# Two graph attention layers with routed mixture-of-experts feed-forward layers over 6,250 nodes

A Trainium2 kernel in raw Bass, and a series of changes to it. Each change is traced through the code, then its result is given.

The kernel runs in phases (`setup`, `project`, `experts`, `attention`, `finish`), each built of one or more `nc.Block()`s in which every engine has its own instruction stream and only semaphores order one engine against another. `project` walks 49 node tiles in 7 trips of 7, computes attention projections or routing scores, and, when routed, scatters each node's row into per-expert regions of `K.XS`; blank rows close each region. `experts` then takes pairs of 256-row tiles, loads weights when the expert changes, and multiplies on the tensor engine with results passing through PSUM. Buffers are reused through `lift` and `freed`, which give each reuse semaphore a head start of one. Semaphores not marked `software` come from two banks that alternate from phase to phase, and the sync engine of each phase clears those of the phase before with `K.clear_last(sp)`.

## The inputs

The reference program's inputs, by name, type and shape:

~~~text
x: float32 [6250, 256]
src: int32 [100000]
dst: int32 [100000]
L0_gnn_weight: float32 [256, 256]
L0_gnn_attn_l: float32 [4, 64]
L0_gnn_attn_r: float32 [4, 64]
L0_ffn_router_w1: float32 [256, 128]
L0_ffn_router_b1: float32 [128]
L0_ffn_router_w2: float32 [128, 6]
L0_ffn_router_b2: float32 [6]
L0_ffn_expert_w1: float32 [6, 256, 256]
L0_ffn_expert_b1: float32 [6, 256]
L0_ffn_expert_w2: float32 [6, 256, 256]
L0_ffn_expert_b2: float32 [6, 256]
L0_ffn_expert_w3: float32 [6, 256, 256]
L0_ffn_expert_b3: float32 [6, 256]
L1_gnn_W: float32 [256, 256]
L1_gnn_att_src: float32 [4, 64]
L1_gnn_att_dst: float32 [4, 64]
L1_gnn_bias: float32 [256]
L1_ffn_Wg: float32 [256, 8]
L1_ffn_bg: float32 [8]
L1_ffn_W1: float32 [8, 256, 1024]
L1_ffn_b1: float32 [8, 1024]
L1_ffn_W2: float32 [8, 1024, 256]
L1_ffn_b2: float32 [8, 256]
~~~

## The kernel

This version passes the check below. Parts that the changes do not touch are left out, as marked.

~~~python
import concourse.bass as bass
from concourse import mybir
from contextlib import ExitStack
F32 = mybir.dt.float32
I32 = mybir.dt.int32
F32R = mybir.dt.float32r
BF16 = mybir.dt.bfloat16
ALU = mybir.AluOpType
ACT = mybir.ActivationFunctionType
AX = mybir.AxisListType
P = 128
NODES, DIM = 6250, 256
EDGES = 100000
HEADS, CH = 4, 64
TILES = -(-NODES // P)
TAIL = NODES - (TILES - 1) * P
BODY = 7
TRIPS = TILES // BODY
assert TRIPS * BODY == TILES
KC = DIM // P
EPS = 1e-5
MT = 256
SUB = MT // P
E0, H0, R0 = 6, 256, 128
E1, H1 = 8, 1024
WIDE = DIM + 1
NODEROWS = TILES * P
MAXT = -(-NODES // MT)
CAP = (MAXT + 1) * MT
NT = (2 * NODES) // MT + E1 + 2
BLANK = max(E0, E1) * CAP
DUMP = BLANK + MT
YDUMP = 2 * NODEROWS
CHUNKS = (6, 6, 5)
OFFS = (0, 6 * P, 12 * P)
SE = sum(CHUNKS) * P
GRAN = 32
NGRAN = EDGES // GRAN
EROWS = 125
ECOLS = EDGES // EROWS
GPR = ECOLS // GRAN
SEG = SE // GRAN
MAXSTEPS = -(-NGRAN // SEG)
HUGE = 1.0e30
class Shared:
    pass
def lift(eng, sems):
    for s in sems:
        eng.sem_inc(s, 1)
def freed(eng, sem, n):
    eng.wait_ge(sem, n + 1)
class Chain:
    def __init__(self, eng, sem, base=0):
        self.eng, self.sem, self.base, self.n = eng, sem, base, 0
    def mark(self, ins):
        self.n += 1
        ins.then_inc(self.sem, 1)
    def settle(self):
        self.eng.wait_ge(self.sem, self.base + self.n)
    def link(self, ins):
        self.mark(ins)
        self.settle()
def gnn_moe(nc, out, x, src, dst, L0_gnn_weight, L0_gnn_attn_l, L0_gnn_attn_r, L0_ffn_router_w1, L0_ffn_router_b1, L0_ffn_router_w2, L0_ffn_router_b2, L0_ffn_expert_w1, L0_ffn_expert_b1, L0_ffn_expert_w2, L0_ffn_expert_b2, L0_ffn_expert_w3, L0_ffn_expert_b3, L1_gnn_W, L1_gnn_att_src, L1_gnn_att_dst, L1_gnn_bias, L1_ffn_Wg, L1_ffn_bg, L1_ffn_W1, L1_ffn_b1, L1_ffn_W2, L1_ffn_b2, upto=99):
    with ExitStack() as whole:
        K = Shared()
        K.nc = nc
        def tools(stack, tag):
            def sb(name, shape, dt=F32):
                return stack.enter_context(nc.sbuf_tensor(f"{tag}_{name}", shape, dt))
            def pb(name, shape, dt=F32):
                return stack.enter_context(nc.psum_tensor(f"{tag}_{name}", shape, dt))
# ... lines 72 to 75 left out
            def sem(name, software=False):
                if software:
                    return whole.enter_context(nc.semaphore(f"{tag}_{name}"))
                if len(used) == len(bank):
                    bank.append(whole.enter_context(nc.semaphore(f"phase{(K.phase - 1) % 2}_{len(bank)}")))
                used.append(bank[len(used)])
                return used[-1]
            return sb, pb, sem
        def clear_last(eng):
            for s in K.last_used:
                eng.sem_clear(s)
# ... lines 87 to 90 left out
        def dram(name, shape, dt=F32):
            return nc.dram_tensor(name, shape, dt, kind="Internal").ap()
# ... lines 93 to 137 left out
def setup(K, src, dst):
    nc = K.nc
    with ExitStack() as stack:
# ... lines 141 to 153 left out
        with nc.Block() as block:
            @block.gpsimd
            def _(gp):
                for n, (t, pat) in enumerate(((K.iota, [[1, 512]]), (K.pid, [[1, 1]]))):
                    nc.gpsimd.iota(t[:, :], pattern=pat, base=0, channel_multiplier=n,
                                   allow_small_or_imprecise_dtypes=True).then_inc(made, 1)
                nc.gpsimd.memset(K.ident[:, :], 0.0).then_inc(made, 1)
                nc.gpsimd.memset(K.ones[:, :], 1.0).then_inc(made, 1)
                gp.wait_ge(made, 4)
                nc.gpsimd.affine_select(out=K.ident[:, :], in_=K.ident[:, :], compare_op=ALU.not_equal, fill=1.0,
                                        base=0, pattern=[[-1, P]], channel_multiplier=1).then_inc(made, 1)
                nc.gpsimd.affine_select(out=K.tri[:, :], in_=K.ones[:, :], compare_op=ALU.is_gt, fill=0.0,
                                        base=0, pattern=[[1, P]], channel_multiplier=-1).then_inc(made, 1)
            @block.vector
            def _(v):
# ... lines 169 to 194 left out
            def _(sp):
                sp.dma_start(dload[:, :], dst.rearrange("(p e) -> p e", p=EROWS)).then_inc(dst_in, 16)
                full = (TILES - 1) * P
                sp.wait_ge(ready, 6)
                for t, s in ((K.dstI, dst), (K.srcI, src)):
                    sp.dma_start(t[:, 0:TILES - 1], s[0:full].rearrange("(t p) -> p t", p=P),
                                 allow_slow_non_contiguous=True).then_inc(loaded, 16)
                    sp.dma_start(t[0:TAIL, TILES - 1:TILES], s[full:NODES].rearrange("(p o) -> p o", o=1)).then_inc(loaded, 16)
                sp.wait_ge(loaded, 16 * 4)
                K.clear_last(sp)
            @block.scalar
            def _(act):
                act.dma_start(K.SRCP[0:EDGES].rearrange("(p e) -> p e", p=EROWS),
                              src.rearrange("(p e) -> p e", p=EROWS)).then_inc(stored, 16)
                act.wait_ge(ready, 6)
                act.dma_start(K.SRCP[EDGES:EDGES + SE].rearrange("(p e) -> p e", p=P), padi[:, :]).then_inc(stored, 16)
                act.dma_start(K.DSTP[EDGES:EDGES + SE].rearrange("(p e) -> p e", p=P), padf[:, :]).then_inc(stored, 16)
                for k in range(2):
                    a = k * NODEROWS + NODES
                    act.dma_start(K.YS[a:(k + 1) * NODEROWS, :], zero[0:NODEROWS - NODES, :]).then_inc(stored, 16)
                act.wait_ge(ready, 18)
                act.dma_start(K.DSTP[0:EDGES].rearrange("(p e) -> p e", p=EROWS), dflt[:, :]).then_inc(stored, 16)
                act.wait_ge(ready, 20)
                for k in range(2):
                    act.dma_start(K.GR[k, :].rearrange("(p g) -> p g", p=EROWS), rng[:, k, :]).then_inc(stored, 16)
                act.wait_ge(stored, 16 * 8)
class EdgeRanges:
# ... lines 222 to 238 left out
    def load(self, gp):
        K = self.K
        gp.dma_start(self.lo[:, :], K.GR[0:1, :].rearrange("o g -> (o g)").partition_broadcast(TILES)).then_inc(self.ranges_in, 16)
        gp.dma_start(self.hi[:, :], K.GR[1:2, :].rearrange("o g -> (o g)").partition_broadcast(TILES)).then_inc(self.ranges_in, 16)
        K.nc.gpsimd.iota(self.idx[:, :], pattern=[[1, NGRAN]], base=0, channel_multiplier=0,
                         allow_small_or_imprecise_dtypes=True).then_inc(self.index_made, 1)
    def turn(self, gp):
        K = self.K
# ... lines 247 to 272 left out
    def table(self, v):
        nc, K = self.K.nc, self.K
        row, inc = self.row, self.inc
        ch = Chain(v, self.step, 13)
        v.wait_ge(self.row_in, 16)
        ch.link(nc.vector.tensor_tensor_scan(inc[0:1, :], K.onesf[0:1, 0:TILES], row[0:1, :, 1], 0.0, ALU.mult, ALU.add))
        ch.mark(nc.vector.tensor_scalar(K.ET[0:1, :, 0], row[0:1, :, 0], float(GRAN), None, ALU.mult))
        ch.mark(nc.vector.tensor_copy(K.ET[0:1, :, 1], row[0:1, :, 1]))
        ch.mark(nc.vector.tensor_tensor(K.ET[0:1, :, 2], inc[0:1, :], row[0:1, :, 1], ALU.subtract))
def project(K, tag, pre, x=None, gat_weights=None, router=None, gate=None):
    nc = K.nc
    with ExitStack() as stack:
# ... lines 285 to 289 left out
        NC = DIM + 8 if gat_weights else (E0 if router else E1)
# ... lines 291 to 297 left out
        w = sb("w", [P, KC, R0 if router else NC])
        if gat_weights:
            att = sb("att", [P, 2, DIM])
            prod = sb("prod", [P, 2, DIM])
        else:
            bias = sb("bias", [P, NC])
            E = NC
            Y = sb("Y", [P, TILES, WIDE])
            token = sb("token", [P, TILES])
            pad = sb("pad", [P, 2, SUB, WIDE])
            lg = sb("lg", [P, BODY, E])
            p = sb("p", [P, BODY, E])
            c = [sb(f"c{k}", [P, BODY, E]) for k in range(2)]
            M = [sb(f"M{k}", [P, BODY, E]) for k in range(2)]
            r = sb("r", [P, BODY, 1])
            rev = sb("rev", [P, E])
            region = sb("region", [P, E])
            Mb = sb("Mb", [P, BODY, E], BF16)
            before = sb("before", [P, E], BF16)
# ... lines 317 to 363 left out
        masks = sem("masks")
        ranks = sem("ranks")
        slots_ready = sem("slots_ready")
        moved = sem("moved")
        sent = [sem(f"sent{k}", software=True) for k in range(2)] if routed else None
        count_in = sem("count_in")
        pad_made = sem("pad_made")
        ends_ready = sem("ends_ready")
        padded = sem("padded")
        lifts = (rows_used, o_ready, pT_ready, y_kept, pO_ready, yT_ready, rh_ready, og_free)
        if routed:
            cnt = sb("cnt", [P, E])
            kt = sb("kt", [P, MAXT])
            cmp = sb("cmp", [P, E, MAXT])
            nt = sb("nt", [P, E])
# ... lines 379 to 387 left out
        def tables(ch):
            V = nc.vector
            v = ch.eng
            WT = K.WT
            v.sem_inc(count_in, 1)
            V.tensor_tensor(WT[:, :, 1:2], WT[:, :, 1:2], WT[:, :, 0:1], ALU.subtract).then_inc(exp_in, 1)
            ch.mark(V.tensor_scalar(kt[:, :], K.iota[:, 0:MAXT], float(MT), None, ALU.mult))
            ch.mark(V.tensor_scalar(tj[:, :], K.iota[:, 0:NT], float(MT), None, ALU.mult))
            v.wait_ge(ranks, TRIPS + 1)
            ch.link(V.tensor_copy(cnt[:, :], pr[:, 0:E]))
            V.tensor_tensor(K.PADS[:, 0:E], cnt[:, :], region[:, :], ALU.add).then_inc(ends_ready, 1)
            ch.link(V.tensor_tensor(cmp[:, :, :], cnt[:, :].rearrange("p (e o) -> p e o", o=1).to_broadcast([P, E, MAXT]),
                                    kt[:, :].rearrange("p (o k) -> p o k", o=1).to_broadcast([P, E, MAXT]), ALU.is_gt))
            ch.link(V.tensor_reduce(nt[:, :].rearrange("p (e o) -> p e o", o=1), cmp[:, :, :], AX.X, ALU.add))
            ch.mark(V.tensor_scalar(skip[:, :], nt[:, :], -float(MT), float(CAP), ALU.mult, ALU.add))
            ch.link(V.tensor_tensor_scan(end[:, :], K.onesf[:, 0:E], nt[:, :], 0.0, ALU.mult, ALU.add))
            ch.mark(V.tensor_scalar(c2[:, 1:NT], K.iota[:, 1:NT], 2.0, end[:, E - 1:E], ALU.mult, ALU.is_lt))
            ch.mark(V.tensor_scalar(ended[:, :], end[:, :], end[:, E - 1:E], None, ALU.is_lt))
            ch.link(V.tensor_tensor(cj[:, :, :], end[:, :].rearrange("p (o e) -> p o e", o=1).to_broadcast([P, NT, E]),
# ... lines 407 to 420 left out
            for at, less in ((2, -1.0), (4, 0.0)):
                ch.mark(V.tensor_tensor_scan(te[:, :, at + 1], K.onesf[:, 0:NT], te[:, :, at], less, ALU.mult, ALU.add))
            ch.settle()
            ch.mark(V.tensor_copy(K.TE[:, :, :], te[:, :, :]))
            v.wait_ge(exp_out, TRIPS + 1 if router else 1)
            ch.link(V.tensor_scalar(WT[:, :, 0:1], WT[:, :, 1:2], 1.0, None, ALU.add))
            ch.link(V.reciprocal(WT[:, :, 0:1], WT[:, :, 0:1]))
            ch.mark(V.tensor_tensor(WT[:, :, 1:2], WT[:, :, 1:2], WT[:, :, 0:1], ALU.mult))
        n_w = 4 if gat_weights else (4 if router else 2)
        n_tables = (3 if pre == "load" else 1) if gat_weights else 0
        def load_results(sp, i):
            freed(sp, rows_used, i * BODY)
            for k in range(2):
                a = i * (BODY * P) + k * NODEROWS
                at = slice(a, a + BODY * P) if isinstance(i, int) else bass.ds(sp.snap(a), BODY * P)
                sp.dma_start(rows[:, k, :, :], K.YS[at, :].rearrange("(t p) d -> p t d", p=P)).then_inc(rows_in, 16)
        def tiles(t, n):
            return slice(t, t + n) if isinstance(t, int) else bass.ds(t, n)
        with nc.Block() as block:
            @block.sync
            def _(sp):
# ... lines 442 to 451 left out
                    sp.dma_start(w2[:, :], r2).then_inc(w_in, 16)
                    sp.dma_start(bias[:, :], b2.partition_broadcast(P)).then_inc(w_in, 16)
                else:
                    wg, bg = gate
                    sp.dma_start(w[:, :, :], wg.rearrange("(k p) n -> p k n", p=P)).then_inc(w_in, 16)
                    sp.dma_start(bias[:, :], bg.partition_broadcast(P)).then_inc(w_in, 16)
                if routed:
                    sp.wait_ge(pad_made, 2)
                    sp.wait_ge(ends_ready, 1)
                    ends = [sp.value_load(K.PADS[0:1, e:e + 1], min_val=0, max_val=BLANK - MT) for e in range(E)]
                    for e, r0 in enumerate([*ends, E * CAP]):
                        at = slice(r0, r0 + MT) if e == E else bass.ds(r0, MT)
                        sp.dma_start(K.XS[at, :].rearrange("(s p) d -> p s d", p=P), pad[:, e % 2, :, :]).then_inc(padded, 16)
                    sp.wait_ge(padded, 16 * (E + 1))
                if gat_weights:
                    if pre == "combine":
                        load_results(sp, 0)
                        load_results(sp, 1)
                    with sp.Fori(0, TRIPS) as i:
                        r0 = sp.snap(i * (BODY * P))
                        if pre == "combine":
                            with sp.If(i < TRIPS - 2):
                                load_results(sp, i + 2)
                        n_st = sp.snap((i + 1) * (32 if pre == "load" else 16))
                        freed(sp, o_ready, i * BODY + BODY)
                        if pre == "load":
                            sp.dma_start(K.T0[bass.ds(r0, BODY * P), :].rearrange("(t p) c -> p t c", p=P),
                                         og[:, :, 0:DIM + 4]).then_inc(stored, 16)
                            sp.dma_start(K.AL[bass.ds(r0, BODY * P), :].rearrange("(t p) c -> p t c", p=P),
                                         og[:, :, DIM + 4:DIM + 8]).then_inc(stored, 16)
                        else:
                            sp.dma_start(K.T1[bass.ds(r0, BODY * P), :].rearrange("(t p) c -> p t c", p=P),
                                         og[:, :, 0:DIM + 4]).then_inc(stored, 16)
                        sp.wait_ge(stored, n_st)
                        sp.sem_inc(og_free, 1)
                K.clear_last(sp)
            @block.gpsimd
            def _(gp):
                lift(gp, lifts)
                if routed:
                    nc.gpsimd.iota(token[:, :], pattern=[[P, TILES]], base=0, channel_multiplier=1,
                                   allow_small_or_imprecise_dtypes=True).then_inc(token_made, 1)
                    nc.gpsimd.iota(pad[:, :, :, DIM].rearrange("p e s -> p (e s)"), pattern=[[P, 2 * SUB]], base=YDUMP,
                                   channel_multiplier=1, allow_small_or_imprecise_dtypes=True).then_inc(pad_made, 1)
                def gather(i):
                    for j in range(BODY):
                        t = i * BODY + j
                        freed(gp, rows_used, max(0, t - BODY + 1))
                        gp.indirect_dma_start(rows[:, j, :], None, K.T0,
                                              bass.IndirectOffsetOnAxis(ap=K.dstI[:, t:t + 1], axis=0)).then_inc(gathered[j], 16)
                        gp.indirect_dma_start(left[:, j, :], None, K.AL,
                                              bass.IndirectOffsetOnAxis(ap=K.srcI[:, t:t + 1], axis=0)).then_inc(gathered[j], 16)
                def scatter(i, k):
                    gp.wait_ge(slots_ready, i + 1)
# ... lines 506 to 511 left out
                if pre == "load":
                    def load(i, to, rows):
                        gp.dma_start(to, rows.rearrange("(t p) d -> p t d", p=P)).then_inc(x_in, 16)
                        gp.wait_ge(x_in, i * 16 + 16)
# ... lines 516 to 535 left out
            def _(v):
# ... lines 537 to 540 left out
                        ch.link(nc.vector.tensor_tensor(prod[:, :, :], att[:, :, :],
                                                        w[:, k:k + 1, 0:DIM].to_broadcast([P, 2, DIM]), ALU.mult))
                        ch.link(nc.vector.tensor_reduce(w[:, k, DIM:DIM + 8],
                                                        prod[:, :, :].rearrange("p n (h c) -> p (n h) c", h=HEADS),
                                                        AX.X, ALU.add))
                if routed:
                    for e in range(2):
                        last = nc.vector.memset(pad[:, e, :, 0:DIM], 0.0)
                    last.then_inc(pad_made, 1)
                    v.wait_ge(token_made, 1)
                    nc.vector.tensor_copy(Y[:, :, DIM], token[:, :]).then_inc(consts, 1)
                    nc.vector.tensor_scalar(rev[:, :], K.iota[:, 0:E], -1.0, float(E), ALU.mult, ALU.add).then_inc(consts, 1)
                    nc.vector.tensor_scalar(region[:, :], K.iota[:, 0:E], float(CAP), None, ALU.mult).then_inc(consts, 1)
                    nc.vector.memset(before[:, :], 0.0).then_inc(consts, 1)
                    v.wait_ge(consts, 4)
                def update(i):
# ... lines 557 to 559 left out
                    if pre == "load":
                        v.wait_ge(x_in, i * 16 + (32 if isinstance(i, int) and i == TRIPS - 1 else 16))
                        v.sem_inc(gate_sem, 1)
                    if pre == "attn0":
# ... lines 564 to 625 left out
                def place(i):
                    V = nc.vector
# ... lines 628 to 672 left out
                    V.tensor_copy(K.POS[:, tiles(t0, BODY), :], pos[:, :, :]).then_inc(slots_ready, 1)
                def move(i, t0):
                    v.wait_ge(sent[0], i * (16 * BODY) + 16 * BODY)
                    nc.vector.tensor_scalar(Y[:, tiles(t0, BODY), DIM:DIM + 1].rearrange("p t o -> p (t o)"), token[:, tiles(t0, BODY)],
                                            float(NODEROWS), None, ALU.add).then_inc(moved, 1)
# ... lines 678 to 688 left out
                if pre == "load":
                    edges.spans(v)
                with v.Fori(1, TRIPS - 3) as i:
                    trip(i)
                trip(TRIPS - 3)
                trip(TRIPS - 2)
                trip(TRIPS - 1)
                if pre == "load":
                    edges.table(v)
                if routed:
                    tables(Chain(v, place_chain, TRIPS * placing))
                    move(TRIPS - 1, (TRIPS - 1) * BODY)
            @block.scalar
            def _(act):
                def deviations(i):
                    if pre == "attn0":
                        act.wait_ge(z_ready, i + 1)
                        nc.scalar.activation(z[:, :, :], z[:, :, :], ACT.Exp).then_inc(exps_done, 1)
                    act.wait_ge(stats_ready, i + 1)
                    nc.scalar.activation(std[:, :, :], mv[:, :, 1:2], ACT.Sqrt, bias=K.eps[:, 0:1]).then_inc(std_ready, 1)
# ... lines 709 to 745 left out
                if routed:
                    act.wait_ge(exp_in, TRIPS + 1 if router else 1)
                    nc.scalar.activation(K.WT[:, :, 1:2], K.WT[:, :, 1:2], ACT.Exp).then_inc(exp_out, 1)
            @block.tensor
            def _(pe):
# ... lines 751 to 778 left out
                def count(i):
# ... lines 780 to 785 left out
                    nc.tensor.matmul(pr[:, 0:BODY * E].rearrange("p (t e) -> p t e", e=E), K.ones[:, :],
                                     before[:, :].rearrange("p (o e) -> p o e", o=1).to_broadcast([P, BODY, E]),
                                     start=False, stop=True).then_inc(ranks, 1)
                def trip(i):
                    for j in range(BODY + 2):
# ... lines 791 to 807 left out
                if routed:
                    pe.wait_ge(count_in, 1)
                    nc.tensor.matmul(pr[:, 0:E], K.ones[:, :], before[:, :], start=True, stop=True).then_inc(ranks, 1)
def experts(K, tag, E, wa, ba, H, func, wm, bm, wl, bl):
    nc = K.nc
    HC = H // P
    units = HC + (H // P if wm is not None else 0)
    with ExitStack() as stack:
        sb, pb, sem = K.tools(stack, tag)
        parted = wm is None
        def parts(name, shape):
            return [sb(f"{name}_{part}", shape, F32R) for part in ("high", "low")] if parted else [sb(name, shape)]
        WA = [parts(f"WA{b}", [P, KC, H]) for b in range(2)]
        WL = [parts(f"WL{b}", [P, HC, DIM]) for b in range(2)]
        WM = [parts(f"WM{b}", [P, HC, H]) for b in range(2)] if wm is not None else None
        rawA = sb("rawA", [P, KC, H])
        rawL = sb("rawL", [P, HC, DIM])
        rawB = sb("rawB", [P, DIM])
        rawM = sb("rawM", [P, HC, H]) if wm is not None else None
        BA = sb("BA", [P, E * HC])
        BM = sb("BM", [P, E * HC]) if wm is not None else None
        BL = [sb(f"BL{b}", [P, DIM]) for b in range(2)]
        xs = [sb(f"xs{b}", [P, SUB, WIDE]) for b in range(2)]
        to_f = [sb(f"to_f{b}", [P, SUB]) for b in range(2)]
        to = [sb(f"to{b}", [P, SUB], I32) for b in range(2)]
        xT = parts("xT", [P, KC, MT])
        full = [sb(f"full{n}", [P, MT]) for n in range(4 if parted else 0)]
        hT = [parts(f"hT{b}", [P, HC, MT]) for b in range(2)]
        mT = [parts(f"mT{b}", [P, HC, MT]) for b in range(2)] if wm is not None else None
        ob = [sb(f"ob{b}", [P, SUB, DIM]) for b in range(2)]
        pX = [pb(f"pX{b}", [P, KC, MT]) for b in range(2)]
        pH = [pb(f"pH{n}", [P, 512]) for n in range(4)]
        pO = [pb(f"pO{n}", [P, 512]) for n in range(2)]
        biases_in = sem("biases_in")
        wa_in = sem("wa_in")
        wm_in = sem("wm_in")
        wl_in = sem("wl_in")
        wa_split = sem("wa_split")
        wm_split = sem("wm_split")
        wl_split = sem("wl_split")
# ... lines 848 to 865 left out
        def field(eng, j, c, top):
            at = slice(j, j + 1) if isinstance(j, int) else bass.ds(j, 1)
            return eng.value_load(K.TE[0:1, at, c:c + 1].rearrange("o a b -> o (a b)"), min_val=0, max_val=top)
        def last_pair(eng):
            return eng.value_load(K.LAST[0:1, 0:1], min_val=0, max_val=(NT - 1) // 2 - 1)
        with nc.Block() as block:
            @block.gpsimd
            def _(gp):
                lift(gp, lifts)
                def split_last(i, b):
                    before = field(gp, i * 2 + b, 3, NT)
                    gp.wait_ge(wl_in, field(gp, i * 2 + b, 5, NT) * 32)
                    freed(gp, tile_done[b], i)
                    gp.sem_inc(passed, 1)
                    nc.gpsimd.tensor_copy(BL[b][:, :], rawB[:, :])
                    if not parted:
                        nc.gpsimd.tensor_copy(WL[b][0][:, :, :], rawL[:, :, :]).then_inc(wl_split, 1)
                        return
                    nc.gpsimd.tensor_copy(WL[b][0][:, :, :], rawL[:, :, :]).then_inc(wl_high, 1)
                    gp.wait_ge(wl_high, before + 1)
                    nc.gpsimd.tensor_tensor(WL[b][1][:, :, :], rawL[:, :, :], WL[b][0][:, :, :], ALU.subtract).then_inc(wl_split, 1)
                split_last(0, 0)
                split_last(0, 1)
                with gp.Fori(0, gp.snap(last_pair(gp) + 1)) as i:
                    for b in range(2):
# ... lines 891 to 897 left out
                        if b == 1:
                            for c in range(2):
                                gp.wait_ge(sent[c], i * (16 * SUB) + 16 * SUB)
                                gp.sem_inc(ob_free[c], 1)
            @block.sync
            def _(sp):
                sp.dma_start(BA[:, :], ba.rearrange("e (c p) -> p (e c)", p=P), allow_slow_non_contiguous=True).then_inc(biases_in, 16)
                if wm is not None:
                    sp.dma_start(BM[:, :], bm.rearrange("e (c p) -> p (e c)", p=P), allow_slow_non_contiguous=True).then_inc(biases_in, 16)
                wa_r = wa.rearrange("e k h -> (e k) h")
                wl_r = wl.rearrange("e h d -> (e h) d")
                wm_r = wm.rearrange("e h d -> (e h) d") if wm is not None else None
                bl_r = bl.rearrange("e d -> (e d)")
                def load(to, in_sem, src, row, rows):
                    sp.dma_start(to[:, :, :], src[bass.ds(row, rows), :].rearrange("(k p) h -> p k h", p=P)).then_inc(in_sem, 16)
                def rows(i, b):
                    r0 = field(sp, i * 2 + b, 1, BLANK)
                    if not isinstance(i, int) or i > 0:
                        freed(sp, pX_ready[b], i)
                        freed(sp, to_ready, i * 2 + b - 1)
                    sp.dma_start(xs[b][:, :, :], K.XS[bass.ds(r0, MT), :].rearrange("(s p) d -> p s d", p=P)).then_inc(x_in[b], 16)
                def weights(i, b):
                    e = field(sp, i * 2 + b, 0, E - 1)
                    before = field(sp, i * 2 + b, 3, NT)
                    ra = sp.snap(e * DIM)
                    rl = sp.snap(e * H)
                    with sp.If(field(sp, i * 2 + b, 4, 1) > 0):
                        freed(sp, wa_split, before)
                        load(rawA, wa_in, wa_r, ra, DIM)
                        if wm is not None:
                            freed(sp, wm_split, before)
                            load(rawM, wm_in, wm_r, rl, H)
                        freed(sp, wl_split, before)
                        load(rawL, wl_in, wl_r, rl, H)
                        sp.dma_start(rawB[:, :], bl_r[bass.ds(ra, DIM)].partition_broadcast(P)).then_inc(wl_in, 16)
                weights(0, 0)
                last = last_pair(sp)
                rows(0, 0)
                rows(0, 1)
                weights(0, 1)
                with sp.Fori(1, sp.snap(last + 1)) as i:
                    for b in range(2):
                        rows(i, b)
                        weights(i, b)
                K.clear_last(sp)
            @block.tensor
            def _(pe):
                def transpose(i, b):
                    pe.wait_ge(x_in[b], i * 16 + 16)
                    if not isinstance(i, int):
                        freed(pe, xT_ready, i * 2 + b - 1)
                    for s in range(SUB):
                        for k in range(KC):
                            last = nc.tensor.transpose(pX[b][:, k, s * P:(s + 1) * P], xs[b][:, s, k * P:(k + 1) * P], K.ident[:, :])
                    last.then_inc(pX_ready[b], 1)
# ... lines 953 to 1009 left out
            def _(act):
                act.wait_ge(biases_in, 16 * n_b)
                with act.Fori(0, act.snap(last_pair(act) + 1)) as i:
                    for b in range(2):
                        e = field(act, i * 2 + b, 0, E - 1)
                        freed(act, tile_done[b], i)
                        for u in range(units):
                            freed(act, pH_ready, (i * 2 + b) * units + u + 1)
                            dst, bias, c = (hT, BA, u) if u < HC else (mT, BM, u - HC)
                            at = bias[:, bass.ds(e * HC + c, 1)]
                            if parted:
                                freed(act, l_ready, (i * 2 + b) * units + max(0, u - 3))
                                nc.scalar.activation(full[u % 4][:, :], pH[u % 4][:, 0:MT], func, bias=at)
                            nc.scalar.activation(dst[b][0][:, c, :], pH[u % 4][:, 0:MT], func, bias=at).then_inc(h_ready, 1)
            @block.vector
            def _(v):
                V = nc.vector
# ... lines 1027 to 1035 left out
                def split_others(i, b, u, before):
# ... lines 1037 to 1042 left out
                    at = slice(u * size, (u + 1) * size)
                    V.tensor_copy(high[:, at], raw[:, at]).then_inc(wa_high, 1)
                    def rest():
                        v.wait_ge(wa_high, before * HC + (u + 1))
# ... lines 1047 to 1079 left out
                def o_out(i, b):
                    freed(v, ob_free[b], i)
                    freed(v, to_ready, i * 2 + b + 1)
                    V.tensor_copy(to[b][:, :], to_f[b][:, :])
                    for s in range(SUB):
                        if s == 0:
                            v.wait_ge(half_ready, i * 2 + b + 1)
                        else:
                            freed(v, tile_done[b], i + 1)
                        V.tensor_tensor(ob[b][:, s, :], pO[s][:, 0:DIM], BL[b][:, :], ALU.add).then_inc(o_ready, 1)
                last = last_pair(v)
                v.wait_ge(wa_in, 16)
                if wm is not None:
                    v.wait_ge(wm_in, 16)
                for u in range(HC if parted else 1):
                    split_others(0, 0, u, 0)()
                x_out(0, 0)
                keep_to(0, 0)
                low(0, 0, True)
                x_out(0, 1)
                keep_to(0, 1)
# ... lines 1101 to 1109 left out
def attention(K, bias_in):
    nc = K.nc
    J = range(len(CHUNKS))
    with ExitStack() as stack:
# ... lines 1114 to 1122 left out
        with nc.Block() as block:
            @block.vector
            def _(v):
                V = nc.vector
                ch = Chain(v, pm)
                AS, ADs = K.AD[:, :, 0:4], K.AD[:, :, 4:8]
                ch.mark(V.tensor_reduce(gm[:, :].rearrange("p (h o) -> p h o", o=1),
                                        K.AD[:, 0:TILES - 1, 0:4].rearrange("p t h -> p h t"), AX.X, ALU.max))
                ch.link(V.tensor_scalar(gt[:, :], K.AD[:, TILES - 1, 0:4], K.vneg[:, 0:1], None, ALU.add))
                V.tensor_tensor(gm[:, :], gm[:, :], gt[:, :], ALU.max).then_inc(gm_ready, 1)
                v.wait_ge(gm_all, 1)
                ch.link(V.tensor_copy(adm[:, :, 0:4], ADs))
                ch.link(V.tensor_tensor(adm[:, :, 4:8], ADs, gt[:, :].rearrange("p (o h) -> p o h", o=1).to_broadcast([P, TILES, HEADS]), ALU.add))
                ch.link(V.scalar_tensor_tensor(adm[:, :, 4:8], adm[:, :, 4:8], 0.2, adm[:, :, 4:8], ALU.mult, ALU.max))
                ch.link(V.tensor_tensor(exs[:, :, :], AS, ADs, ALU.add))
                ch.link(V.scalar_tensor_tensor(exs[:, :, :], exs[:, :, :], 0.2, exs[:, :, :], ALU.mult, ALU.max))
                ch.link(V.tensor_tensor(exs[:, :, :], exs[:, :, :], adm[:, :, 4:8], ALU.subtract))
                V.tensor_scalar(exs[:, :, :], exs[:, :, :], 0.0, None, ALU.min).then_inc(self_z, 1)
            @block.gpsimd
            def _(gp):
                gp.wait_ge(gm_ready, 1)
                nc.gpsimd.partition_all_reduce(gt[:, :], gm[:, :], P, bass.bass_isa.ReduceOp.max).then_inc(gm_all, 1)
            @block.scalar
            def _(act):
                act.wait_ge(self_z, 1)
                nc.scalar.activation(exs[:, :, :], exs[:, :, :], ACT.Exp)
# ... lines 1149 to 1151 left out
        G = [sb(f"G{j}", [P, CHUNKS[j], DIM + 4]) for j in J]
        OH = [sb(f"OH{j}", [P, CHUNKS[j], P]) for j in J]
        OT = [sb(f"OT{j}", [P, CHUNKS[j], P]) for j in J]
        Z = [sb(f"Z{j}", [P, CHUNKS[j], HEADS]) for j in J]
        own = sb("own", [P, DIM + 4])
        cur = sb("cur", [P, 8])
        TI = sb("TI", [P, P])
        TP = sb("TP", [P, 1])
        ACC = sb("ACC", [P, DIM + 4])
# ... lines 1161 to 1182 left out
        NJ = len(CHUNKS)
        lifts = (own_used, acc_done, *scored, *onehots, *agg_done)
        START, STEP, END = 3, 3 * NJ, 5
# ... lines 1186 to 1190 left out
        with nc.Block() as block:
            @block.sync
            def _(sp):
                sp.dma_start(bias[:, :], bias_in.partition_broadcast(P)).then_inc(bias_ld, 16)
                with sp.Fori(0, TILES) as t:
                    n, s0 = tile_steps(sp, t)
                    base = sp.value_load(K.ET[0:1, bass.ds(t, 1), 0:1].rearrange("o a b -> o (a b)"), min_val=0, max_val=EDGES - GRAN)
                    r0 = sp.snap(t * P)
                    freed(sp, own_used, t)
                    sp.dma_start(own[:, :], K.T1[bass.ds(r0, P), :]).then_inc(own_in, 16)
                    with sp.Fori(0, n) as g:
                        s = sp.snap(s0 + g)
                        e0 = nc.s_assert_within(sp.snap(base + g * SE), 0, EDGES, skip_runtime_bounds_check_because=
                                                "a step begins before its tile's last edge, and SE edges of padding follow the last")
                        at = [sp.snap(e0 + OFFS[j]) for j in J]
                        for j in J:
                            ne = CHUNKS[j] * P
                            freed(sp, scored[j], s)
                            sp.dma_start(idx[j][:, :], K.SRCP[bass.ds(at[j], ne)].rearrange("(p c) -> p c", p=P)).then_inc(src_in[j], 16)
                            freed(sp, onehots[j], s)
                            sp.dma_start(dcol[j][:, :], K.DSTP[bass.ds(at[j], ne)].rearrange("(p c) -> p c", p=P)).then_inc(dst_in[j], 16)
                            sp.dma_start(drow[j][:, :], K.DSTP[bass.ds(at[j], ne)].partition_broadcast(P)).then_inc(dst_in[j], 16)
                K.clear_last(sp)
            @block.gpsimd
            def _(gp):
                lift(gp, lifts)
                n, s0 = tile_steps(gp, TILES - 1)
                with gp.Fori(0, gp.snap(s0 + n)) as s:
                    for j in J:
                        gp.wait_ge(src_in[j], s * 16 + 16)
                        freed(gp, agg_done[j], s)
                        gp.sem_inc(passed, 1)
                        for c in range(CHUNKS[j]):
                            gp.indirect_dma_start(G[j][:, c, :], None, K.T1,
                                                  bass.IndirectOffsetOnAxis(ap=idx[j][:, c:c + 1], axis=0)).then_inc(gathered[j], 16)
            @block.vector
            def _(v):
                V = nc.vector
# ... lines 1229 to 1275 left out
                def tile(t, before):
# ... lines 1277 to 1279 left out
                    ch.mark(V.tensor_scalar(TP[:, :], TP[:, :], float(P), None, ALU.add))
                    V.tensor_copy(cur[:, :], adm[:, bass.ds(t, 1), :].rearrange("p o k -> p (o k)")).then_inc(cur_ready, 1)
                    ch.settle()
                    first_group(ch, s0)
# ... lines 1284 to 1295 left out
                    with v.If(n > 1):
                        with v.Fori(1, n) as g:
# ... lines 1298 to 1302 left out
                            assert cs.n == STEP
                V.tensor_scalar(TI[:, :], K.iota[:, 0:P], -float(P), None, ALU.add).then_inc(init, 1)
                V.tensor_scalar(TP[:, :], K.pid[:, :], -float(P), None, ALU.add).then_inc(init, 1)
                v.wait_ge(init, 2)
# ... lines 1307 to 1316 left out
            def _(act):
                n, s0 = tile_steps(act, TILES - 1)
                with act.Fori(0, act.snap(s0 + n)) as s:
                    for j in J:
                        freed(act, scored[j], s + 1)
                        nc.scalar.activation(G[j][:, :, DIM:DIM + 4], Z[j][:, :, :], ACT.Exp).then_inc(ex_ready, 1)
            @block.tensor
            def _(pe):
                def destinations(s, j):
                    freed(pe, onehots[j], s + 1)
                    freed(pe, scored[j], s)
                    for c in range(CHUNKS[j]):
                        last = nc.tensor.matmul(pAd[j][:, 8 * c:8 * c + 8], OT[j][:, c, :], cur[:, :], start=True, stop=True)
                    last.then_inc(ad_ready, 1)
                def aggregate(s, j):
                    pe.wait_ge(msg_ready, s * NJ + j + 1)
                    for c in range(CHUNKS[j]):
                        last = nc.tensor.matmul(pAgg[:, 0:DIM + 4], OH[j][:, c, :], G[j][:, c, :],
                                                start=(j == 0 and c == 0), stop=(j == NJ - 1 and c == CHUNKS[j] - 1))
                    last.then_inc(agg_done[j], 1)
                with pe.Fori(0, TILES) as t:
                    n, s0 = tile_steps(pe, t)
                    pe.wait_ge(cur_ready, t + 1)
                    pe.sem_inc(passed, 1)
                    with pe.Fori(0, n) as g:
                        s = pe.snap(s0 + g)
                        destinations(s, 0)
                        destinations(s, 1)
                        freed(pe, acc_done, s)
                        aggregate(s, 0)
                        destinations(s, 2)
                        aggregate(s, 1)
                        aggregate(s, 2)
def finish(K, out, combine):
    nc = K.nc
    with ExitStack() as stack:
# ... lines 1353 to 1358 left out
        with nc.Block() as block:
            @block.scalar
            def _(act):
                for i in range(TRIPS if combine else 0):
                    b = i % 2
                    if i >= 2:
                        act.wait_ge(done, (i - 1) * BODY)
                    for k in range(2):
                        a = k * NODEROWS + i * BODY * P
                        act.dma_start(rows[2 * b + k][:, :, :],
                                      K.YS[a:a + BODY * P, :].rearrange("(t p) d -> p t d", p=P)).then_inc(rows_in[b], 16)
            @block.vector
            def _(v):
                for i in range(TRIPS if combine else 0):
                    b = i % 2
                    v.wait_ge(rows_in[b], 32 * (i // 2 + 1))
                    for k in range(2):
                        if k:
                            v.wait_ge(half, (i + 1) * BODY)
                        for j in range(BODY):
                            t = i * BODY + j
                            nc.vector.scalar_tensor_tensor(K.X[:, t, :], rows[2 * b + k][:, j, :], K.WT[:, t, k:k + 1], K.X[:, t, :],
                                                           ALU.mult, ALU.add).then_inc(done if k else half, 1)
            @block.sync
            def _(sp):
                for i in range(TRIPS):
                    a, b = i * BODY, min((i + 1) * BODY, TILES - 1)
                    if combine:
                        sp.wait_ge(done, (i + 1) * BODY)
                    sp.dma_start(out[a * P:b * P, :].rearrange("(t p) d -> p t d", p=P), K.X[:, a:b, :]).then_inc(stored, 16)
                sp.dma_start(out[(TILES - 1) * P:NODES, :], K.X[0:TAIL, TILES - 1, :]).then_inc(stored, 16)
                sp.wait_ge(stored, 16 * (TRIPS + 1))
                K.clear_last(sp)
_INS = ['x', 'src', 'dst', 'L0_gnn_weight', 'L0_gnn_attn_l', 'L0_gnn_attn_r', 'L0_ffn_router_w1', 'L0_ffn_router_b1',
# ... lines 1393 to 1395 left out
def kernel(**inputs):
# ... lines 1397 to 1402 left out
    for name in _INS:
        a = _np.ascontiguousarray(inputs[name])
        arrays[f"in_{name}_dram"] = a
        args[name] = nc.dram_tensor(f"in_{name}_dram", a.shape, _mybir.dt.from_np(a.dtype), kind="ExternalInput").ap()
    out = nc.dram_tensor("out_dram", (NODES, DIM), _mybir.dt.float32, kind="ExternalOutput").ap()
# ... lines 1408 to 1411 left out
~~~

## The check

Each version is built for the chip and then run in the instruction-level simulator with its race detector on. The run must end, and the outputs must be finite and agree with the reference within bounds. A version can fail by a data race (a PSUM bank conflict among them), a semaphore race, a deadlock, NaN or inf, wrong values, a read of memory that it has not written, or a refusal by the build. The simulator fills memory that was never written with NaN and refuses most reads of bytes that still belong to an earlier tile.

## Change 1, to the kernel above

~~~diff
--- before.py
+++ after.py
@@ -304,7 +304,6 @@
             E = NC
             Y = sb("Y", [P, TILES, WIDE])
             token = sb("token", [P, TILES])
-            pad = sb("pad", [P, 2, SUB, WIDE])
             lg = sb("lg", [P, BODY, E])
             p = sb("p", [P, BODY, E])
             c = [sb(f"c{k}", [P, BODY, E]) for k in range(2)]
@@ -367,9 +366,6 @@
         moved = sem("moved")
         sent = [sem(f"sent{k}", software=True) for k in range(2)] if routed else None
         count_in = sem("count_in")
-        pad_made = sem("pad_made")
-        ends_ready = sem("ends_ready")
-        padded = sem("padded")
         lifts = (rows_used, o_ready, pT_ready, y_kept, pO_ready, yT_ready, rh_ready, og_free)
         if routed:
             cnt = sb("cnt", [P, E])
@@ -395,7 +391,7 @@
             ch.mark(V.tensor_scalar(tj[:, :], K.iota[:, 0:NT], float(MT), None, ALU.mult))
             v.wait_ge(ranks, TRIPS + 1)
             ch.link(V.tensor_copy(cnt[:, :], pr[:, 0:E]))
-            V.tensor_tensor(K.PADS[:, 0:E], cnt[:, :], region[:, :], ALU.add).then_inc(ends_ready, 1)
+            ch.mark(V.tensor_tensor(K.PADS[:, 0:E], cnt[:, :], region[:, :], ALU.add))
             ch.link(V.tensor_tensor(cmp[:, :, :], cnt[:, :].rearrange("p (e o) -> p e o", o=1).to_broadcast([P, E, MAXT]),
                                     kt[:, :].rearrange("p (o k) -> p o k", o=1).to_broadcast([P, E, MAXT]), ALU.is_gt))
             ch.link(V.tensor_reduce(nt[:, :].rearrange("p (e o) -> p e o", o=1), cmp[:, :, :], AX.X, ALU.add))
@@ -455,14 +451,6 @@
                     wg, bg = gate
                     sp.dma_start(w[:, :, :], wg.rearrange("(k p) n -> p k n", p=P)).then_inc(w_in, 16)
                     sp.dma_start(bias[:, :], bg.partition_broadcast(P)).then_inc(w_in, 16)
-                if routed:
-                    sp.wait_ge(pad_made, 2)
-                    sp.wait_ge(ends_ready, 1)
-                    ends = [sp.value_load(K.PADS[0:1, e:e + 1], min_val=0, max_val=BLANK - MT) for e in range(E)]
-                    for e, r0 in enumerate([*ends, E * CAP]):
-                        at = slice(r0, r0 + MT) if e == E else bass.ds(r0, MT)
-                        sp.dma_start(K.XS[at, :].rearrange("(s p) d -> p s d", p=P), pad[:, e % 2, :, :]).then_inc(padded, 16)
-                    sp.wait_ge(padded, 16 * (E + 1))
                 if gat_weights:
                     if pre == "combine":
                         load_results(sp, 0)
@@ -491,8 +479,6 @@
                 if routed:
                     nc.gpsimd.iota(token[:, :], pattern=[[P, TILES]], base=0, channel_multiplier=1,
                                    allow_small_or_imprecise_dtypes=True).then_inc(token_made, 1)
-                    nc.gpsimd.iota(pad[:, :, :, DIM].rearrange("p e s -> p (e s)"), pattern=[[P, 2 * SUB]], base=YDUMP,
-                                   channel_multiplier=1, allow_small_or_imprecise_dtypes=True).then_inc(pad_made, 1)
                 def gather(i):
                     for j in range(BODY):
                         t = i * BODY + j
@@ -544,9 +530,6 @@
                                                         prod[:, :, :].rearrange("p n (h c) -> p (n h) c", h=HEADS),
                                                         AX.X, ALU.add))
                 if routed:
-                    for e in range(2):
-                        last = nc.vector.memset(pad[:, e, :, 0:DIM], 0.0)
-                    last.then_inc(pad_made, 1)
                     v.wait_ge(token_made, 1)
                     nc.vector.tensor_copy(Y[:, :, DIM], token[:, :]).then_inc(consts, 1)
                     nc.vector.tensor_scalar(rev[:, :], K.iota[:, 0:E], -1.0, float(E), ALU.mult, ALU.add).then_inc(consts, 1)
@@ -696,8 +679,8 @@
                 if pre == "load":
                     edges.table(v)
                 if routed:
+                    move(TRIPS - 1, (TRIPS - 1) * BODY)
                     tables(Chain(v, place_chain, TRIPS * placing))
-                    move(TRIPS - 1, (TRIPS - 1) * BODY)
             @block.scalar
             def _(act):
                 def deviations(i):
@@ -827,6 +810,7 @@
         BA = sb("BA", [P, E * HC])
         BM = sb("BM", [P, E * HC]) if wm is not None else None
         BL = [sb(f"BL{b}", [P, DIM]) for b in range(2)]
+        pad = sb("pad", [P, 2, SUB, WIDE])
         xs = [sb(f"xs{b}", [P, SUB, WIDE]) for b in range(2)]
         to_f = [sb(f"to_f{b}", [P, SUB]) for b in range(2)]
         to = [sb(f"to{b}", [P, SUB], I32) for b in range(2)]
@@ -838,6 +822,8 @@
         pX = [pb(f"pX{b}", [P, KC, MT]) for b in range(2)]
         pH = [pb(f"pH{n}", [P, 512]) for n in range(4)]
         pO = [pb(f"pO{n}", [P, 512]) for n in range(2)]
+        pad_made = sem("pad_made")
+        padded = sem("padded")
         biases_in = sem("biases_in")
         wa_in = sem("wa_in")
         wm_in = sem("wm_in")
@@ -872,6 +858,8 @@
             @block.gpsimd
             def _(gp):
                 lift(gp, lifts)
+                nc.gpsimd.iota(pad[:, :, :, DIM].rearrange("p e s -> p (e s)"), pattern=[[P, 2 * SUB]], base=YDUMP,
+                               channel_multiplier=1, allow_small_or_imprecise_dtypes=True).then_inc(pad_made, 1)
                 def split_last(i, b):
                     before = field(gp, i * 2 + b, 3, NT)
                     gp.wait_ge(wl_in, field(gp, i * 2 + b, 5, NT) * 32)
@@ -930,8 +918,14 @@
                         freed(sp, wl_split, before)
                         load(rawL, wl_in, wl_r, rl, H)
                         sp.dma_start(rawB[:, :], bl_r[bass.ds(ra, DIM)].partition_broadcast(P)).then_inc(wl_in, 16)
+                sp.wait_ge(pad_made, 2)
+                for e in range(E):
+                    r0 = sp.value_load(K.PADS[0:1, e:e + 1], min_val=0, max_val=BLANK - MT)
+                    sp.dma_start(K.XS[bass.ds(r0, MT), :].rearrange("(s p) d -> p s d", p=P), pad[:, e % 2, :, :]).then_inc(padded, 16)
+                sp.dma_start(K.XS[E * CAP:E * CAP + MT, :].rearrange("(s p) d -> p s d", p=P), pad[:, E % 2, :, :]).then_inc(padded, 16)
+                sp.wait_ge(padded, 16 * (E + 1))
+                last = last_pair(sp)
                 weights(0, 0)
-                last = last_pair(sp)
                 rows(0, 0)
                 rows(0, 1)
                 weights(0, 1)
@@ -1087,6 +1081,9 @@
                         else:
                             freed(v, tile_done[b], i + 1)
                         V.tensor_tensor(ob[b][:, s, :], pO[s][:, 0:DIM], BL[b][:, :], ALU.add).then_inc(o_ready, 1)
+                for e in range(2):
+                    last = V.memset(pad[:, e, :, 0:DIM], 0.0)
+                last.then_inc(pad_made, 1)
                 last = last_pair(v)
                 v.wait_ge(wa_in, 16)
                 if wm is not None:
~~~

The change moves the `pad` buffer, its filling and its stores into `K.XS` from `project` to `experts`, and puts the last `move` before `tables`. Two things are to be checked: whether the `padded` wait covers every blank-row store before `rows` reads `K.XS`, and whether the last `move` can get its `sent[0]` count without anything that `tables` signals.

In `experts` the sync engine issues E stores and one more at `E * CAP`, each adding 16 to `padded`, and then runs `sp.wait_ge(padded, 16 * (E + 1))`: 112 for six experts, 144 for eight. That is the sum of all increments, and the Trainium skill's DMA page says the full count means the data has landed. `rows(0, 0)` stands later in the same stream. `pad_made` reaches 2 from the iota, placed before `split_last(0, 0)`, and from the memsets, placed before `v.wait_ge(wa_in, 16)`, so neither needs a weight that sync loads afterwards. A blank block ends at most at row 6250 + 256 = 6506 of its region, below `CAP` = 6656.

The last `move` waits for `sent[0]` at 6 * 112 + 112 = 784. `scatter` waits for `slots_ready` at `i + 1`, and the line that raises it is in `place`, whose seven runs `TRIPS * placing` already counts when `tables` begins. `tables` visibly raises `count_in`, `exp_in` and its own chain, none of them awaited in what is printed of `scatter`. The scatter therefore completes, `move` goes on, and `tables` follows.

Verdict: it passes the check.

Result: the version passed the check.

## Change 2, on top of change 1

~~~diff
--- before.py
+++ after.py
@@ -679,8 +679,8 @@
                 if pre == "load":
                     edges.table(v)
                 if routed:
+                    tables(Chain(v, place_chain, TRIPS * placing))
                     move(TRIPS - 1, (TRIPS - 1) * BODY)
-                    tables(Chain(v, place_chain, TRIPS * placing))
             @block.scalar
             def _(act):
                 def deviations(i):
@@ -933,7 +933,6 @@
                     for b in range(2):
                         rows(i, b)
                         weights(i, b)
-                K.clear_last(sp)
             @block.tensor
             def _(pe):
                 def transpose(i, b):
~~~

The change puts the last `move` after `tables` again and removes `K.clear_last(sp)` from the sync engine's stream in `experts`. Two things are to be checked: whether every semaphore in `K.last_used` is zero when a later phase takes it from `bank` again, and whether the final scatter into `K.XS` needs `moved` no earlier than `tables` lets it come.

`sem` draws from a bank whose names carry `(K.phase - 1) % 2`, so phases alternate between two banks, and `clear_last` zeroes `K.last_used`, the semaphores of the phase before. The routed `project` of the first layer, `experts`, and the `project` with `pre == "combine"` follow one another; the first and the third share a bank. The phase between them must clear it, and its `K.clear_last(sp)` is gone.

The third phase thus starts on the first one's final counts. Both run the same function. `n_w` is 4 with `router` and 4 with `gat_weights`, so `w_in` already stands at 4 * 16 = 64, the count that the new parameters would bring. The vector engine goes straight to `ch.link(nc.vector.tensor_tensor(prod[:, :, :], att[:, :, :],` while `att` has not arrived and its bytes are still those of an earlier phase's buffer.

At the other place, the printed waits in `tables`, besides those on its own chain, are on `ranks`, raised by the tensor engine, and `exp_out`, raised by the scalar engine. Neither needs the last scatter, so `moved` only comes later. The uncleared bank decides.

Verdict: it reads memory that it has not written, or goes out of bounds.

Result: the version read memory that it had not written, or went out of bounds.

~~~text
RuntimeError: Attempt to read data for sbuf tensor b0_att (id: 137) accessed memory that's potentially conflicting with
  - a1_Y (line 69, 
~~~

## Change 3, on top of change 1

~~~diff
--- before.py
+++ after.py
@@ -679,8 +679,8 @@
                 if pre == "load":
                     edges.table(v)
                 if routed:
+                    tables(Chain(v, place_chain, TRIPS * placing))
                     move(TRIPS - 1, (TRIPS - 1) * BODY)
-                    tables(Chain(v, place_chain, TRIPS * placing))
             @block.scalar
             def _(act):
                 def deviations(i):
@@ -918,14 +918,14 @@
                         freed(sp, wl_split, before)
                         load(rawL, wl_in, wl_r, rl, H)
                         sp.dma_start(rawB[:, :], bl_r[bass.ds(ra, DIM)].partition_broadcast(P)).then_inc(wl_in, 16)
+                weights(0, 0)
                 sp.wait_ge(pad_made, 2)
-                for e in range(E):
-                    r0 = sp.value_load(K.PADS[0:1, e:e + 1], min_val=0, max_val=BLANK - MT)
+                ends = [sp.value_load(K.PADS[0:1, e:e + 1], min_val=0, max_val=BLANK - MT) for e in range(E)]
+                last = last_pair(sp)
+                for e, r0 in enumerate(ends):
                     sp.dma_start(K.XS[bass.ds(r0, MT), :].rearrange("(s p) d -> p s d", p=P), pad[:, e % 2, :, :]).then_inc(padded, 16)
                 sp.dma_start(K.XS[E * CAP:E * CAP + MT, :].rearrange("(s p) d -> p s d", p=P), pad[:, E % 2, :, :]).then_inc(padded, 16)
                 sp.wait_ge(padded, 16 * (E + 1))
-                last = last_pair(sp)
-                weights(0, 0)
                 rows(0, 0)
                 rows(0, 1)
                 weights(0, 1)
~~~

The change puts `tables` before the last `move` and, in `experts`, runs `weights(0, 0)` and loads all `ends` and `last` before the pad stores. Two things are to be checked: whether the sync engine's registers hold every `ends` value and `last` until their uses, and whether `pad_made` can reach 2 and `padded` its full count before `rows(0, 0)` reads `K.XS`.

`ends` is a list with one `value_load` result per expert, at most 8, and `last` makes nine values. They are loaded after `weights(0, 0)`, so that call's own loads and snaps come before them. Between the loads and their uses the stream holds the pad stores, which read `r0` through `bass.ds(r0, MT)`, the wait on `padded`, then `rows` and `weights`, which load fields of `K.TE` into values of their own. The starting kernel, which passes, holds the same list of E `ends` in `project`. No printed line assigns to an element of `ends` or to the sync engine's `last` again, so `sp.snap(last + 1)` still sees the value loaded.

`pad_made` needs two signals. The iota gives one directly after `lift(gp, lifts)`, before `split_last(0, 0)` can wait on `wl_in`; the second memset gives the other, before `v.wait_ge(wa_in, 16)`. Neither waits for the sync engine. The stores then add 16 each, E + 1 times, and `sp.wait_ge(padded, 16 * (E + 1))` asks for exactly 112 or 144 ahead of `rows(0, 0)`. `weights(0, 0)` fills `rawA`, `rawL`, `rawB` and, where `wm` is given, `rawM`, and touches neither `pad` nor `K.XS`, so running it earlier disturbs no store.

Verdict: it passes the check.

Result: the version passed the check.
